# A change to a kernel

A Trainium2 kernel in raw Bass. Each change is traced through the code before it is run; then its result is given, and at the end why.

## The inputs

From the reference program:

~~~python
kernel_name = 'mk_gps_d1_gnn_r8_83e2a5'
~~~

The reference program's inputs, by name, type and shape:

~~~text
x: float32 [12500, 256]
src: int32 [200000]
dst: int32 [200000]
edge_weight: float32 [200000]
L0_gnn_weight: float32 [256, 256]
L0_mix_Wq: float32 [256, 256]
L0_mix_bq: float32 [256]
L0_mix_Wk: float32 [256, 256]
L0_mix_bk: float32 [256]
L0_mix_Wv: float32 [256, 256]
L0_mix_bv: float32 [256]
L0_mix_Wo: float32 [256, 256]
L0_mix_bo: float32 [256]
L0_mix_W1: float32 [256, 1024]
L0_mix_b1: float32 [1024]
L0_mix_W2: float32 [1024, 256]
L0_mix_b2: float32 [256]
L0_mix_ln1_g: float32 [256]
L0_mix_ln1_b: float32 [256]
L0_mix_ln2_g: float32 [256]
L0_mix_ln2_b: float32 [256]
L0_ffn_sW1: float32 [256, 256]
L0_ffn_sb1: float32 [256]
L0_ffn_sW2: float32 [256, 128]
L0_ffn_sb2: float32 [128]
L0_ffn_sW3: float32 [128, 256]
L0_ffn_sb3: float32 [256]
L0_ffn_eW1: float32 [4, 256, 128]
L0_ffn_eb1: float32 [4, 128]
L0_ffn_eW2: float32 [4, 128, 64]
L0_ffn_eb2: float32 [4, 64]
L0_ffn_eW3: float32 [4, 64, 256]
L0_ffn_eb3: float32 [4, 256]
L0_ffn_gW: float32 [256, 4]
L0_ffn_gb: float32 [4]
~~~

## The kernel

This version passes the check below. Parts that the changes do not touch are left out, as marked.

~~~python
from contextlib import ExitStack
import concourse.bass as bass
from concourse import mybir
ALU = mybir.AluOpType
ACT = mybir.ActivationFunctionType
AX = mybir.AxisListType
F32, BF16, I32 = mybir.dt.float32, mybir.dt.bfloat16, mybir.dt.int32
N, D, E = 12500, 256, 200000
T = 125
NT = N // T
P = 128
H2 = D // P
HEADS, DH = 8, 32
HPH = P // DH
# ... lines 15 to 18 left out
KVW = P + HPH
COLS = E // T
RB, ST = 10, 4
SUPER = RB * ST
SUPERS = COLS // SUPER
BLOCKS = COLS // RB
CAP = 36
RW = 2
ROW = CAP * RW
# ... lines 28 to 33 left out
REGION = SLOTS + 64
RECORDS = NT * REGION
ZEROS = REGION * RW // 4
TURN_A = 5
# ... lines 38 to 44 stand in the diff
class Steps:
    def __init__(self, engine, sem, base=0):
        self.engine, self.sem, self.base, self.n = engine, sem, base, 0
    def issue(self, instruction):
        self.n += 1
        instruction.then_inc(self.sem, 1)
    def settle(self):
        self.engine.wait_ge(self.sem, self.base + self.n)
    def then(self, instruction):
        self.issue(instruction)
        self.settle()
def build(nc, x, src, dst, edge_weight, Wg, Wq, bq, Wk, bk, Wv, bv, Wo, bo, W1, b1, W2, b2, g1, be1, g2, be2,
          sW1, sb1, sW2, sb2, sW3, sb3, eW1, eb1, eW2, eb2, eW3, eb3, gW, gb, out):
    ctx = ExitStack()
    with ctx:
        def sb(name, shape, dt=F32):
            return ctx.enter_context(nc.sbuf_tensor(name, shape, dt))
        def sem(name):
# ... lines 63 to 69 stand in the diff
        q_d = nc.dram_tensor("q_phi", [NT, P, H2 * T], F32, kind="Internal").ap()
        table_d = nc.dram_tensor("edge_table", [RECORDS, RW], F32, kind="Internal").ap()
        wg = sb("wg", [P, H2, D])
        wq, wk, wv, wo = (sb(n, [P, H2, D]) for n in ("wq", "wk", "wv", "wo"))
        w1 = sb("w1", [P, H2, FF])
        w2 = sb("w2", [P, FC, D])
        sw1 = sb("sw1", [P, H2, D])
        sw2 = sb("sw2", [P, H2, P])
        sw3 = sb("sw3", [P, D])
        ew1 = sb("ew1", [P, H2, NE, P])
        ew2 = sb("ew2", [P, NE, EH2])
        ew3 = sb("ew3", [EH2 + 1, NE, D])
        gw = sb("gw", [P, H2, NE])
        bqc, b1c = sb("bqc", [P, H2]), sb("b1c", [P, FC])
# ... lines 84 to 90 stand in the diff
        iota_s = sb("iota_s", [T, CAP])
        ones_b = sb("ones_b", [T, P], BF16)
        ones_c = sb("ones_c", [P, 1])
        before = sb("before", [T, T], BF16)
        upto = sb("upto", [T, T], BF16)
        iota_b = sb("iota_b", [T, NT], BF16)
        tiebreak = sb("tiebreak", [T, NE, NE])
        kvb = sb("kvb", [P, H2, KVW])
        late_i = sb("late", [T, 1], I32)
        zero_b = sb("zero_b", [T, P], BF16)
        acc_p = sb("acc", [P, NT, D])
        sb3x = sb("sb3x", [EH2 + 1, D])
        WORK = 54 * 1024 // 4
        GENERAL = 30 * 256
        work = sb("work", [P, WORK])
        acc_flat_p = acc_p[:, :, :].rearrange("p a b -> p (a b)")
        acc, acc_flat = acc_p[0:T, :, :], acc_flat_p[0:T]
        top = [0]
        def carve(shape, dt=F32, memory=work):
            words = 1
            for s in shape[1:]:
                words *= s
            words = words if dt != BF16 else -(-words // 2)
            a = memory[0:shape[0], top[0]:top[0] + words]
            top[0] += words
            assert top[0] <= memory.shape[1], top[0]
            if dt != F32:
                a = a.bitcast(dt)
            if len(shape) > 2:
                names = "abcd"[:len(shape) - 1]
                a = a.rearrange(f"p ({' '.join(names)}) -> p {' '.join(names)}",
                                **{k: s for k, s in zip(names, shape[1:])})
            return a
        src_i, dst_i = (carve([T, COLS], I32) for _ in range(2))
        wgt, grp, rel = (carve([T, COLS]) for _ in range(3))
        iota_i = carve([T, P], I32)
# ... lines 127 to 134 stand in the diff
        stage = [carve([NT, ROW + 1], F32, acc_flat) for _ in range(4)]
        row_i = [carve([NT, 1], I32, acc_flat) for _ in range(PER_TURN)]
# ... lines 137 to 143 stand in the diff
        region_i, full_i = (carve([NT, 1], I32, acc_flat) for _ in range(2))
        most = carve([NT, 4], F32, acc_flat)
        top[0] = 0
        qe, qr = (carve([P, H2 * T]) for _ in range(2))
# ... lines 148 to 150 left out
        rowbuf = [[carve([P, D], F32, acc_flat_p) for _ in range(CH)] for _ in range(2)]
# ... lines 152 to 158 left out
        xr, xo, mixed = ([carve([T, D], F32, acc_flat_p) for _ in range(2)] for _ in range(3))
        zr = carve([T, H2, HPH], F32, acc_flat_p)
        at, r1, x1, r2 = (carve([T, D], F32, acc_flat_p) for _ in range(4))
# ... lines 162 to 164 left out
        xs = [carve([T, D]) for _ in range(2)]
        res = [carve([T, D]) for _ in range(2)]
        yn = carve([T, D])
# ... lines 168 to 181 left out
        edge_row = carve([T, D])
        edge_i, edge_w, edge_f, edge_s = carve([T, 1], I32), carve([T, 1]), carve([T, 1]), carve([T, NT // SPAN])
        span_o = carve([T, NT // SPAN])
        assert top[0] <= GENERAL
# ... lines 186 to 199 stand in the diff
            "kb_made", "ke_made", "qe_made", "kphi_made", "qphi_made", "kv_added"))
        xn_stored = sems("xn_stored", TURN_A)
        sup_stored, q_stored = sems("sup_stored", 2), sems("q_stored", 2)
        kvb_made, fold_ps, v_step = sem("kvb_made"), sem("fold_ps"), sem("v_step")
        recs_in, landed, q_in, xr_in, xo_in = (sems("recs_in", 2), sems("landed", 8), sems("q_in", 2), sems("xr_in", 2),
                                               sems("xo_in", 2))
        mix_stored, out_stored = sems("mix_stored", 2), sems("out_stored", 2)
        at_ps, at_made, atT_ps, atT_made, wo_ps, r1_made, x1_made, rows_ps_T, x1T_made, h_ps, h_made, ff_ps, r2_made = (
            sem(n) for n in ("at_ps", "at_made", "atT_ps", "atT_made", "wo_ps", "r1_made", "x1_made", "rows_ps_T",
                             "x1T_made", "h_ps", "h_made", "ff_ps", "r2_made"))
        acc_made, gidx_made, eq_made, onehot_made, chunk_ps, agg_read = (sem(n) for n in (
            "acc_made", "gidx_made", "eq_made", "onehot_made", "chunk_ps", "agg_read"))
        yn_made, yT_made, s1_ps, e1_ps, l1_made, l2_ps, s2_made, l2_made, l3_ps, l3_read, gate_read, res_made = (
            sem(n) for n in ("yn_made", "yT_made", "s1_ps", "e1_ps", "l1_made", "l2_ps", "s2_made", "l2_made", "l3_ps",
                             "l3_read", "gate_read", "res_made"))
        logits_made, gexp_go, gexp_made = sem("logits_made"), sem("gexp_go"), sem("gexp_made")
        all_in, wide_made, edge_made, edge_in, wide_hot_made, wide_ps, wide_read, wide_step = (sem(n) for n in (
# ... lines 217 to 221 left out
        blocks = [(w[:, :, :], d.rearrange("(h p) n -> p h n", p=P)) for w, d in
                  ((wg, Wg), (wq, Wq), (wk, Wk), (wv, Wv), (wo, Wo), (w1, W1), (w2, W2), (sw1, sW1), (sw2, sW2), (gw, gW))]
        blocks += [(sw3[:, :], sW3), (ew2[:, :, :], eW2.rearrange("e p n -> p e n")),
                   (ew3[0:EH2, :, :], eW3.rearrange("e p n -> p e n")),
# ... lines 226 to 232 stand in the diff
        MAGIC = 12582912.0
        with nc.Block() as block:
            @block.sync
            def _(sp):
                for a, d in ((src_i, src), (dst_i, dst), (wgt, edge_weight)):
                    sp.dma_start(a, d.rearrange("(p c) -> p c", p=T)).then_inc(edges_in, 16)
                for a, d in blocks + broadcasts:
                    sp.dma_start(a, d).then_inc(loads, 16)
# ... lines 241 to 247 stand in the diff
                for j in range(TURN_A):
                    sp.sem_inc(xn_stored[j], 16)
                sp.wait_ge(loads, 16 * n_loads)
            @block.gpsimd
            def _(pool):
# ... lines 253 to 262 left out
                pool.iota(iota_s[:, :], pattern=[[1, CAP]], base=int(MARK), channel_multiplier=0,
                          allow_small_or_imprecise_dtypes=True).then_inc(pool_step, 1)
                pool.memset(kvb[:, :, :], 0.0).then_inc(pool_step, 1)
# ... lines 266 to 275 left out
                pool.affine_select(out=before[:, :], in_=ones_b[:, 0:T], compare_op=ALU.is_gt, fill=0.0, base=0,
                                   pattern=[[1, T]], channel_multiplier=-1).then_inc(pool_step, 1)
                pool.affine_select(out=upto[:, :], in_=ones_b[:, 0:T], compare_op=ALU.is_ge, fill=0.0, base=0,
# ... lines 279 to 282 left out
                pool.affine_select(out=before[:, :], in_=before[:, :], compare_op=ALU.not_equal, fill=MARK, base=0,
                                   pattern=[[-1, T]], channel_multiplier=1).then_inc(pool_step, 1)
                pool.affine_select(out=upto[:, :], in_=upto[:, :], compare_op=ALU.not_equal, fill=1.0 - MARK, base=0,
# ... lines 286 to 290 left out
            def _(dve):
                s = Steps(dve, dve_step)
                dve.wait_ge(made, 4)
                s.issue(dve.tensor_copy(iota_b[:, :], iota_i[:, 0:NT]))
                s.issue(dve.tensor_copy(row_i[0], region_i))
                s.issue(dve.memset(most, 0.0))
                dve.wait_ge(edges_in, 48)
                s.then(dve.tensor_scalar(grp, src_i, -float(T // 2), 1.0 / T, ALU.add, ALU.mult))
                s.then(dve.tensor_scalar(grp, grp, MAGIC, None, ALU.add))
                s.then(dve.tensor_scalar(grp, grp, -MAGIC, None, ALU.add))
                s.issue(dve.tensor_copy(grp_b, grp))
                s.then(dve.scalar_tensor_tensor(rel, grp, -float(T), src_i, ALU.mult, ALU.add))
                s.issue(dve.scalar_tensor_tensor(rec[:, :, 0], dst_i, float(1 << LOW), rel, ALU.mult, ALU.add))
                s.then(dve.tensor_copy(rec[:, :, 1], wgt))
        ranks = [banks[h][0:T, 0:ST * NT] for h in range(2)]
        groups = grp_b.rearrange("p (s k r) -> p s r k", s=SUPERS, k=ST)
        records = rec.rearrange("p (b r) w -> p b r w", r=RB)
        rows_ps = banks[2][0:NT, 0:ROW + 1]
        kv_sum = [banks[7][:, f * (P + 1):(f + 1) * (P + 1)] for f in range(H2)]
        def first_pass(engine, turn, **ends):
            turn(0, 0, packs=False)
            turn(0, 1)
            with engine.Fori(1, TURNS_A // 2 - 1) as a:
                for u in range(2):
                    turn(a, u)
            turn(TURNS_A // 2 - 1, 0)
            turn(TURNS_A // 2 - 1, 1, last=True)
        with nc.Block() as block:
            @block.sync
            def _(sp):
                def turn(a, u, packs=True, last=False):
                    i = 2 * a + u
                    for j in range(TURN_A):
                        t = TURN_A * i + j
                        sp.wait_ge(xn_made, t + 1)
                        sp.dma_start(xn_d[bass.ds(t * T, T), :], xn[j]).then_inc(xn_stored[j], 16)
                        if not last:
                            sp.dma_start(xt[j], x[bass.ds((t + TURN_A) * T, T), :]).then_inc(x_in[j], 16)
                    for j in range(TURN_A):
                        t, v = TURN_A * i + j, (TURN_A * u + j) % 2
                        sp.wait_ge(sup_read, t + 2)
                        sp.dma_start(support_d[bass.ds(t * T, T), :], sup[v]).then_inc(sup_stored[v], 16)
                        sp.wait_ge(qphi_made, t + 2)
                        sp.dma_start(q_d[bass.ds(t, 1)].rearrange("t p c -> (t p) c"), qphi[v]).then_inc(q_stored[v], 16)
                for j in range(TURN_A):
                    sp.dma_start(xt[j], x[j * T:(j + 1) * T, :]).then_inc(x_in[j], 16)
                first_pass(sp, turn)
                for v in range(2):
                    sp.wait_ge(sup_stored[v], 16 * (NT // 2) + 16)
                    sp.wait_ge(q_stored[v], 16 * (NT // 2) + 16)
                for j in range(TURN_A):
                    sp.wait_ge(xn_stored[j], 16 * TURNS_A + 16)
            @block.gpsimd
            def _(pool):
                with pool.Fori(0, BLOCKS // PER_TURN) as i:
                    for q in range(PER_TURN):
                        m = PER_TURN * i + q
# ... lines 348 to 350 left out
                        pool.sem_inc(pool_go, 1)
                        pool.indirect_dma_start(table_d, bass.IndirectOffsetOnAxis(row_i[q][:, 0:1], 0),
# ... lines 353 to 355 left out
            def _(pe):
                def turn_x(t, j):
                    pe.wait_ge(xn_made, t + 1)
# ... lines 359 to 373 stand in the diff
                    if not (isinstance(m, int) and m == 0):
                        pe.wait_ge(staged, m)
                    for r in range(RB):
                        mm = pe.matmul(rows_ps, hot_f[q % 2][:, r], packed[q % 2][:, r], start=r == 0, stop=r == RB - 1)
                    mm.then_inc(placed, 1)
                def pack_late(i, q):
                    if not (isinstance(i, int) and i == 1 and q == 0):
# ... lines 381 to 386 stand in the diff
                    mm.then_inc(kv_added, 1)
                def turn(a, u, packs=True, last=False):
                    i, q = 2 * a + u, 0
# ... lines 390 to 397 stand in the diff
                            pack_late(i, q)
# ... lines 399 to 411 stand in the diff
                            for f in range(H2):
                                mm = pe.matmul(banks[6][:, m * T:(m + 1) * T], wq[:, f, m * P:(m + 1) * P], rows_T[f],
                                               start=f == 0, stop=f == H2 - 1)
                        mm.then_inc(q_ps, 1)
                        if j < TURN_A - 1:
                            turn_x(t + 1, j + 1)
                        pe.wait_ge(sup_read, t + 1)
                        for f in range(H2):
                            mm = pe.matmul(banks[4][0:T, 0:D], rows_T[f], wg[:, f, :], start=f == 0, stop=f == H2 - 1)
                        mm.then_inc(sup_ps, 1)
                        if packs and SPREAD[j] > 1:
                            pack_late(i, q)
                            q += 1
                        if not last and j == TURN_A - 1:
                            turn_x(t + 1, 0)
                pe.matmul(banks[7][:, 0:3 * P], zero_b[:, :], zero_b[:, :].unsqueeze(1).to_broadcast([T, 3, P]),
                          start=True, stop=False, skip_group_check=True)
# ... lines 429 to 431 left out
                for q in range(PER_TURN + 1):
                    pack_late(TURNS_A, q)
                pe.wait_ge(late_ready, 1)
                pe.matmul(banks[0][0:1, 0:1], most[:, 3:4], ones_c[0:NT, :], start=True, stop=True).then_inc(late_ps, 1)
                for m in range(FC):
                    for f in range(H2):
                        mm = pe.matmul(banks[1][:, m:m + 1], w1[:, f, m * P:(m + 1) * P], b2c[:, f:f + 1], start=f == 0,
                                       stop=f == H2 - 1)
# ... lines 440 to 452 stand in the diff
                        act.wait_ge(scattered, 16 * m - 32)
                        act.wait_ge(late_step, m - 2)
                        act.wait_ge(row_made, m - 2)
                    act.copy(stage[q % 4], rows_ps).then_inc(staged, 1)
                def evict_late(i, q):
                    if not (isinstance(i, int) and i == 1 and q == 0):
                        evict(PER_TURN * (i - 1) + q - 1, (q - 1) % PER_TURN)
                def turn(a, u, packs=True, last=False):
# ... lines 461 to 471 stand in the diff
                        act.activation(kr, kb, ACT.Relu).then_inc(ke_made, 1)
                        if packs:
                            evict_late(i, q)
                            q += 1
                        act.wait_ge(q_ps, t + 1)
                        act.wait_ge(qphi_made, t + 1)
                        for m in range(H2):
                            act.activation(qe[:, m * T:(m + 1) * T], banks[6][:, m * T:(m + 1) * T], ACT.Exp,
                                           bias=bqc[:, m:m + 1])
                        for m in range(H2):
                            mm = act.activation(qr[:, m * T:(m + 1) * T], banks[6][:, m * T:(m + 1) * T], ACT.Relu,
                                                bias=bqc[:, m:m + 1])
# ... lines 484 to 489 stand in the diff
                        act.wait_ge(sup_stored[v], 16 * (TURN_A * a + (TURN_A * u + j) // 2) + 16)
                        act.wait_ge(sup_ps, t + 1)
                        act.copy(sup[v], banks[4][0:T, 0:D]).then_inc(sup_read, 1)
                        if second:
                            evict_late(i, q)
# ... lines 495 to 504 stand in the diff
                evict_late(TURNS_A, PER_TURN)
            @block.vector
            def _(dve):
                def row_moments(a, i, j):
                    dve.wait_ge(x_in[j], 16 * i + 16)
                    a.then(dve.bn_stats(stats6[:, j, :], xt[j]))
                    dve.sem_inc(gate, 1)
                    a.issue(dve.bn_aggr(mean_var[:, j, :], stats6[:, j, :]))
                def normalise_rows(a, i):
                    a.settle()
                    a.then(dve.tensor_scalar(var4, mean_var[:, :, 1], LN_EPS, None, ALU.add))
                    a.then(dve.tensor_scalar(t4.bitcast(I32), var4.bitcast(I32), 1, None, ALU.logical_shift_right))
                    a.then(dve.tensor_scalar(rstd4.bitcast(I32), t4.bitcast(I32), -1.0, float(0x5F3759DF), ALU.mult,
                                             ALU.add))
                    for _ in range(3):
                        a.then(dve.tensor_tensor(t4, rstd4, rstd4, ALU.mult))
# ... lines 521 to 539 stand in the diff
                    dve.tensor_tensor(most[:, 0:1], most[:, 0:1], stage[q % 4][:, ROW:ROW + 1], ALU.max).then_inc(late_step, 1)
                    if not (isinstance(m, int) and m < PER_TURN):
                        dve.wait_ge(scattered, 16 * m + 32 - 16 * (PER_TURN - 1))
                    dve.wait_ge(row_made, m + 1)
                    dve.scalar_tensor_tensor(row_i[(q + 1) % PER_TURN], row_i[q], stage[q % 4][:, ROW:ROW + 1], full_i,
                                             ALU.add, ALU.min).then_inc(row_made, 1)
                def place_block(m, u, q):
# ... lines 547 to 553 stand in the diff
                        next_row(m - 2, (q - 2) % PER_TURN)
                    dve.wait_ge(place_made, m + 2)
                    if not (isinstance(m, int) and m < 2):
                        dve.wait_ge(placed, m - 1)
                    dve.tensor_tensor(packed[q % 2][:, :, 0:ROW].rearrange("p r (s w) -> p r s w", w=RW),
                                      place.unsqueeze(3).to_broadcast([T, RB, CAP, RW]),
                                      records[:, bass.ds(m, 1)].rearrange("p b r w -> p (b r) w").unsqueeze(2)
                                      .to_broadcast([T, RB, CAP, RW]), ALU.mult).then_inc(packed_made, 1)
                def turn(p, u, packs=True, last=False):
                    i, q = 2 * p + u, 0
# ... lines 564 to 600 stand in the diff
                        dve.scalar_tensor_tensor(qphi[v], qe, 1.0, qr, ALU.min, ALU.add).then_inc(qphi_made, 1)
                        if packs and SPREAD[j] > 1:
                            place_block(PER_TURN * (i - 1) + q, 1 - u, q)
                            q += 1
# ... lines 605 to 619 stand in the diff
                next_row(BLOCKS - 1, PER_TURN - 1)
                s = Steps(dve, flag_step)
                dve.wait_ge(late_step, BLOCKS + 1)
                dve.wait_ge(row_made, BLOCKS + 1)
                s.issue(dve.tensor_scalar(most[:, 1:2], most[:, 0:1], float(CAP), None, ALU.is_gt))
                s.then(dve.tensor_tensor(most[:, 2:3], row_i[0], region_i, ALU.subtract))
                s.then(dve.scalar_tensor_tensor(most[:, 3:4], most[:, 2:3], float(SLOTS), most[:, 1:2], ALU.is_gt, ALU.add))
                dve.sem_inc(late_ready, 1)
                dve.wait_ge(late_ps, 1)
                s.then(dve.tensor_scalar(late_i[0:1, :], banks[0][0:1, 0:1], 1.0, None, ALU.min))
                dve.wait_ge(fold_ps, 1)
                s.then(dve.tensor_tensor(b1c[:, :], b1c[:, :], banks[1][:, 0:FC], ALU.subtract))
                dve.wait_ge(kv_added, NT + 1)
# ... lines 633 to 640 stand in the diff
        def real(t):
            return not isinstance(t, int) or 0 <= t < NT
        def need(engine, semaphore, value):
            if not (isinstance(value, int) and value <= 0):
# ... lines 645 to 653 left out
        agg = [banks[h][0:T, 0:D] for h in range(2)]
        ff_ps_rows, xT_cols, yT_cols = banks[2][0:T, 0:D], banks[2][:, 0:H2 * T], banks[2][:, H2 * T:2 * H2 * T]
        wo_rows, shared_ps = banks[5][0:T, 0:D], banks[5][0:T, 0:D]
        s1_cols, s2_cols, e_cols = banks[5][:, 0:H2 * T], banks[5][:, 0:T], banks[6]
        expert_ps = [banks[6 + e // 2][0:T, e % 2 * D:(e % 2 + 1) * D] for e in range(NE)]
        attn, atT_cols = banks[7][0:T, 0:H2 * KVW], banks[7][:, 0:H2 * T]
        logits_rows = banks[7][0:T, 0:NE]
        mv_mean = [mean_var3[:, c, 0:1] for c in range(3)]
        rstd = [root3[:, c:c + 1] for c in range(3)]
        def store_result(sp, t, h, count):
            sp.wait_ge(res_made, count)
            sp.dma_start(out[bass.ds(t * T, T), :], res[h]).then_inc(out_stored[h], 16)
# ... lines 666 to 693 left out
        def first_hidden(act, n):
            act.wait_ge(s1_ps, n + 1)
            for m in range(H2):
                act.activation(s1T[:, m, :], s1_cols[:, m * T:(m + 1) * T], ACT.Relu, bias=sb1c[:, m:m + 1])
            act.wait_ge(e1_ps, n + 1)
            for e in range(NE):
                mm = act.activation(e1T[:, e, :], e_cols[:, e * T:(e + 1) * T], ACT.Relu, bias=eb1c[:, e:e + 1])
            mm.then_inc(l1_made, 1)
        def second_hidden(act, n):
            act.wait_ge(l2_ps, n + 1)
            need(act, l3_ps, n)
            act.activation(s2T, s2_cols, ACT.Relu, bias=sb2c[:, 0:1]).then_inc(s2_made, 1)
            for e in range(NE):
                mm = act.activation(e2T[0:EH2, e, :], e_cols[0:EH2, e * T:(e + 1) * T], ACT.Relu, bias=eb2c[:, e:e + 1])
# ... lines 708 to 711 left out
        def row_stats(s, dve, c, source):
            s.then(dve.bn_stats(stats3[:, c, :], source))
            dve.sem_inc(gate, 1)
            s.issue(dve.bn_aggr(mean_var3[:, c, :], stats3[:, c, :]))
        def roots(s, dve, between):
            s.settle()
            s.then(dve.tensor_scalar(var3, mean_var3[:, :, 1], LN_EPS, None, ALU.add))
# ... lines 719 to 729 left out
        def normal_rows(s, dve, n, h):
            dve.tensor_scalar(yn, xs[h], mv_mean[2], rstd[2], ALU.subtract, ALU.mult).then_inc(yn_made, 1)
        def largest(s, dve):
            s.issue(dve.tensor_reduce(gstat[:, 0:1], logit, AX.X, ALU.max))
        def ask_exp(s, dve):
            s.settle()
            dve.tensor_scalar(soft, logit, gstat[:, 0:1], None, ALU.subtract).then_inc(gexp_go, 1)
# ... lines 737 to 743 left out
        def route_first(s, dve, n):
            dve.wait_ge(logits_made, n + 1)
            dve.tensor_tensor(logit, logits_rows, gbr[:, :], ALU.add).then_inc(gate_read, 1)
# ... lines 747 to 769 left out
        def combine(s, dve, n, h, use):
# ... lines 771 to 778 left out
            dve.sem_inc(l3_read, 1)
            dve.sem_inc(res_made, 1)
        with nc.Block() as block:
            @block.sync
            def _(sp):
                regions = table_d.rearrange("(t n) w -> t n w", n=REGION)
                def step(k, i, h):
# ... lines 786 to 790 left out
                    if real(k + 4):
                        need(sp, at_ps, k + 3)
                        sp.dma_start(qT[h], q_d[bass.ds(k + 4, 1)].rearrange("t p c -> (t p) c")).then_inc(q_in[h], 16)
                    if real(k + 2):
                        need(sp, r1_made, k + 1)
                        sp.dma_start(xr[h], xn_d[bass.ds((k + 2) * T, T), :]).then_inc(xr_in[h], 16)
                    if real(k + 1):
                        need(sp, acc_made, k)
                        sp.dma_start(xo[1 - h], x[bass.ds((k + 1) * T, T), :]).then_inc(xo_in[1 - h], 16)
                    if real(k):
                        sp.wait_ge(acc_made, k + 1)
                        sp.dma_start(mix_d[bass.ds(k * T, T), :], mixed[h]).then_inc(mix_stored[h], 16)
# ... lines 803 to 809 left out
            def _(pool):
                def gathers(g, i, h):
                    for q in range(4):
# ... lines 813 to 815 left out
                        pool.sem_inc(pool_go, 1)
# ... lines 817 to 826 left out
            def _(pe):
# ... lines 828 to 920 left out
                pe.wait_ge(kvb_made, 4 * HPH)
                pipeline(pe, step)
            @block.scalar
            def _(act):
                def scale(k, h, chunks):
                    if not real(k + 1):
                        return
                    for c in chunks:
# ... lines 929 to 931 left out
                        act.activation(onehot[1 - h][c], equal[:, c, :], ACT.Copy,
                                       scale=recs[1 - h][:, c, 1:2]).then_inc(onehot_made, 1)
                def hidden(t, half):
# ... lines 935 to 937 left out
                    for m in range(half * FC // 2, (half + 1) * FC // 2):
                        mm = act.activation(hT[:, m, :], banks[3 + half][:, m % 4 * T:(m % 4 + 1) * T], ACT.Relu,
                                            bias=b1c[:, m:m + 1])
                    if half:
                        mm.then_inc(h_made, 1)
                def step(k, i, h):
                    if real(k + 1) or real(k - 1):
                        act.wait_ge(rows_ps_T, k + 2)
                    if real(k + 1):
                        act.copy(x1T, xT_cols).then_inc(x1T_made, 1)
                    if real(k - 1):
                        act.copy(yT, yT_cols).then_inc(yT_made, 1)
# ... lines 950 to 956 left out
                    if real(k + 2):
                        act.wait_ge(atT_ps, k + 3)
                        act.copy(atT, atT_cols).then_inc(atT_made, 1)
# ... lines 960 to 966 left out
            def _(dve):
# ... lines 968 to 977 left out
                def edge_sums(s, k, h):
                    dve.wait_ge(chunk_ps, CH * k + CH)
                    dve.wait_ge(acc_made, k + 1)
                    dve.tensor_tensor(xs[h], agg[h], mixed[h], ALU.add).then_inc(agg_read, 1)
# ... lines 982 to 994 left out
                def step(s, k, i, h):
# ... lines 996 to 1004 left out
                    if more:
                        s.then(dve.scalar_tensor_tensor(r1, r1, mv_mean[0], rows["g1r"][:, :], ALU.subtract, ALU.mult))
                        dve.scalar_tensor_tensor(x1, r1, rstd[0], rows["be1r"][:, :], ALU.mult, ALU.add).then_inc(x1_made, 1)
# ... lines 1008 to 1012 left out
                    if real(k):
                        s.then(dve.scalar_tensor_tensor(r2, r2, mv_mean[1], rows["g2r"][:, :], ALU.subtract, ALU.mult))
                        need(dve, mix_stored[h], 16 * i)
                        dve.scalar_tensor_tensor(mixed[h], r2, rstd[1], xo[h], ALU.mult, ALU.add).then_inc(acc_made, 1)
# ... lines 1017 to 1023 left out
                        s.issue(dve.tensor_tensor(xr[h], xr[h], rows["bor"][:, :], ALU.add))
                    if more:
                        dve.wait_ge(xo_in[1 - h], 16 * nxt + 16)
                        s.issue(dve.tensor_tensor(xo[1 - h], xo[1 - h], rows["be2r"][:, :], ALU.add))
# ... lines 1028 to 1031 left out
                    if more:
# ... lines 1033 to 1035 left out
                        dve.tensor_tensor(r2, ff_ps_rows, x1, ALU.add).then_inc(r2_made, 1)
# ... lines 1037 to 1040 left out
                    if real(k + 2):
                        dve.wait_ge(wo_ps, k + 3)
                        s.settle()
                        dve.tensor_tensor(r1, wo_rows, xr[h], ALU.add).then_inc(r1_made, 1)
# ... lines 1045 to 1052 left out
                front.issue(dve.tensor_tensor(rows["be1r"][:, :], rows["be1r"][:, :], rows["b2r"][:, :], ALU.add))
# ... lines 1054 to 1066 left out
        with nc.Block() as block:
# ... lines 1068 to 1079 left out
            def _(pool):
                with pool.If(pool.value_load(late_i[0:1, 0:1], min_val=0, max_val=1) > 0):
# ... lines 1082 to 1085 left out
                    with pool.Fori(0, COLS) as c:
                        pool.wait_ge(edge_made, c + 1)
                        pool.sem_inc(pool_go, 1)
# ... lines 1089 to 1115 left out
            def _(act):
                with act.If(act.value_load(late_i[0:1, 0:1], min_val=0, max_val=1) > 0):
                    with act.Fori(NT, 2 * NT) as n:
                        act.wait_ge(rows_ps_T, n + 3)
                        act.copy(yT, yT_cols).then_inc(yT_made, 1)
# ... lines 1121 to 1125 left out
            def _(dve):
                with dve.If(dve.value_load(late_i[0:1, 0:1], min_val=0, max_val=1) > 0):
                    dve.wait_ge(all_in, 64)
                    dve.wait_ge(wide_made, 2)
                    with dve.Fori(0, COLS) as c:
                        w = Steps(dve, wide_step, 4 * c)
                        dve.sem_inc(gate, 1)
# ... lines 1133 to 1136 left out
                        dve.sem_inc(edge_made, 1)
                        w.then(dve.tensor_scalar(edge_s, span_o, edge_f[:, 0:1], -1.0, ALU.subtract, ALU.mult))
                        for k in range(NT // SPAN):
                            n = NT // SPAN * c + k
                            dve.tensor_scalar(wide_hot, wide, edge_s[:, k:k + 1], edge_w[:, 0:1], ALU.is_equal,
                                              ALU.mult).then_inc(wide_hot_made, 1)
# ... lines 1143 to 1148 left out
                    with dve.Fori(0, NT // 2) as i:
                        s = Steps(dve, v_step, steps_done[0] + LATE_STEPS * i)
                        for h in range(2):
                            t = 2 * i + h
                            n = NT + t
                            dve.tensor_copy(xs[h], acc_flat[:, bass.ds(t * D, D)]).then_inc(agg_read, 1)
# ... lines 1155 to 1188 left out
~~~

## The check

Each version is built for the chip and then run in the instruction-level simulator with its race detector on. The run must end, and the outputs must be finite and agree with the reference within bounds. A version can fail by a data race, a semaphore race, a deadlock, NaN or inf, wrong values, a read of memory that it has not written, or a refusal by the build. The simulator fills memory that was never written with NaN and refuses most reads of bytes that still belong to an earlier tile.

## Change 1, to the kernel above

~~~diff
--- before.py
+++ after.py
@@ -38,7 +38,7 @@
 TURNS_A = NT // TURN_A
 PER_TURN = 2 * ST
 SPREAD = (2, 2, 2, 1, 1)
-A_FRONT, A_STEPS = 25, 25
+A_FRONT, A_STEPS = 26, 26
 STEPS, LATE_STEPS = 48, 70
 assert SUPERS == 2 * TURNS_A and RB == 2 * TURN_A and sum(SPREAD) == PER_TURN and COLS * T == E
 assert RECORDS < 1 << 24 and NT * T == N
@@ -63,7 +63,9 @@
             return ctx.enter_context(nc.semaphore(name))
         def sems(name, n):
             return [sem(f"{name}{i}") for i in range(n)]
-        banks = [ctx.enter_context(nc.psum_tensor(f"bank{i}", [P, 512], F32)) for i in range(8)]
+        both = ctx.enter_context(nc.psum_tensor("bank01", [P, 2, 512], F32))
+        banks = [both[:, h, :] for h in range(2)]
+        banks += [ctx.enter_context(nc.psum_tensor(f"bank{i}", [P, 512], F32)) for i in range(2, 8)]
         support_d = nc.dram_tensor("support_rows", [N, D], F32, kind="Internal").ap()
         xn_d = nc.dram_tensor("xn_rows", [N, D], F32, kind="Internal").ap()
         mix_d = nc.dram_tensor("mixed_rows", [N, D], F32, kind="Internal").ap()
@@ -84,7 +86,7 @@
         sb1c, sb2c = sb("sb1c", [P, H2]), sb("sb2c", [P, 1])
         eb1c, eb2c = sb("eb1c", [P, NE]), sb("eb2c", [EH2, NE])
         b2c = sb("b2c", [P, H2])
-        rows = {n: sb(n, [T, D]) for n in ("bkr", "bvr", "bor", "g1r", "be1r", "b2r", "g2r", "be2r")}
+        rows = {n: sb(n, [P if n == "bvr" else T, D]) for n in ("bkr", "bvr", "bor", "g1r", "be1r", "b2r", "g2r", "be2r")}
         gbr = sb("gbr", [T, NE])
         ident = sb("ident", [P, P])
         iota_n = sb("iota_n", [P, T])
@@ -127,8 +129,8 @@
         top[0] = 0
         rec = carve([T, COLS, RW], F32, acc_flat)
         grp_b = carve([T, COLS], BF16, acc_flat)
-        hot = [[carve([T, RB, ST, NT], BF16, acc_flat) for _ in range(2)] for _ in range(2)]
-        slot = [[carve([T, RB, ST], F32, acc_flat) for _ in range(2)] for _ in range(2)]
+        hot = [carve([T, RB, 2, ST, NT], BF16, acc_flat) for _ in range(2)]
+        slot = [carve([T, RB, 2, ST], F32, acc_flat) for _ in range(2)]
         hot_f = [carve([T, RB, NT], F32, acc_flat) for _ in range(2)]
         place = carve([T, RB, CAP], F32, acc_flat)
         packed = [carve([T, RB, ROW + 1], F32, acc_flat) for _ in range(2)]
@@ -137,7 +139,7 @@
         xt, xn = ([carve([T, D], F32, acc_flat) for _ in range(TURN_A)] for _ in range(2))
         sup = [carve([T, D], F32, acc_flat) for _ in range(2)]
         stats6, mean_var = carve([T, TURN_A, 6], F32, acc_flat), carve([T, TURN_A, 2], F32, acc_flat)
-        var4, rstd4, t4 = (carve([T, TURN_A], F32, acc_flat) for _ in range(3))
+        var4, rstd4, t4, shift4 = (carve([T, TURN_A], F32, acc_flat) for _ in range(4))
         kb, ke, kr, kphi = (carve([T, D], F32, acc_flat) for _ in range(4))
         vt = carve([T, H2, P + 1], F32, acc_flat)
         zeros = carve([NT, ZEROS], F32, acc_flat)
@@ -186,14 +188,14 @@
         gate = sem("gate")
         loads, made, pool_step, edges_in = sem("loads"), sem("made"), sem("pool_step"), sem("edges_in")
         dve_step, cleared = sem("dve_step"), sem("cleared")
-        hot_made, rank_ps, rank_read = sems("hot_made", 2), sems("rank_ps", 2), sems("rank_read", 2)
+        hot_made, rank_ps, rank_read = sem("hot_made"), sem("rank_ps"), sem("rank_read")
         place_made, packed_made, cast_made, placed, staged = (sem(n) for n in (
             "place_made", "packed_made", "cast_made", "placed", "staged"))
         row_made, scattered, pool_go = sem("row_made"), sem("scattered"), sem("pool_go")
         late_step, late_ps, late_ready, flag_step = (sem(n) for n in (
             "late_step", "late_ps", "late_ready", "flag_step"))
         x_in = sems("x_in", TURN_A)
-        a_step, xn_made, xT_ps, xnT_made = (sem(n) for n in ("a_step", "xn_made", "xT_ps", "xnT_made"))
+        a_step, norms_made, xn_made, xT_ps, xnT_made = (sem(n) for n in ("a_step", "norms_made", "xn_made", "xT_ps", "xnT_made"))
         sup_ps, kv_ps, q_ps, sup_read, kv_read = (sem(n) for n in (
             "sup_ps", "kv_ps", "q_ps", "sup_read", "kv_read"))
         kb_made, ke_made, qe_made, kphi_made, qphi_made, kv_added = (sem(n) for n in (
@@ -226,7 +228,7 @@
                    (ew3[EH2:EH2 + 1, :, :], eb3.rearrange("(a e) n -> a e n", a=1)),
                    (sb3x[EH2:EH2 + 1, :], sb3.rearrange("(a n) -> a n", a=1))]
         blocks += [(ew1[:, :, e, :], eW1[e].rearrange("(h p) n -> p h n", p=P)) for e in range(NE)]
-        broadcasts = [(rows[n][:, :], d.partition_broadcast(T)) for n, d in
+        broadcasts = [(rows[n][:, :], d.partition_broadcast(P if n == "bvr" else T)) for n, d in
                       (("bkr", bk), ("bvr", bv), ("bor", bo), ("g1r", g1), ("be1r", be1), ("b2r", b2), ("g2r", g2),
                        ("be2r", be2))] + [(gbr[:, :], gb.partition_broadcast(T))]
         n_loads = len(columns) + len(blocks) + len(broadcasts)
@@ -241,7 +243,7 @@
                 with nc.allow_non_contiguous_dma(reason="bias columns, once"):
                     for a, d in columns:
                         sp.dma_start(a, d).then_inc(loads, 16)
-                for s, n in ((rank_read[0], 1), (rank_read[1], 1), (kphi_made, 1), (qphi_made, 1), (sup_read, 1),
+                for s, n in ((rank_read, 1), (kphi_made, 1), (qphi_made, 1), (sup_read, 1),
                              (kv_read, 1), (kv_added, 1), (sup_stored[0], 16), (sup_stored[1], 16), (q_stored[0], 16),
                              (q_stored[1], 16), (place_made, 1), (row_made, 1), (late_step, 1), (wide_read, 1)):
                     sp.sem_inc(s, n)
@@ -359,15 +361,17 @@
                     for f in range(H2):
                         mm = pe.transpose(banks[3][:, f * T:(f + 1) * T], xn[j][:, f * P:(f + 1) * P], ident[0:T, 0:T])
                     mm.then_inc(xT_ps, 1)
-                def rank(i, u, r, h):
+                def rank(i, u, r):
                     n = RB * i + r
-                    pe.wait_ge(rank_read[h], n + 1)
-                    if r:
-                        pe.matmul(ranks[h], upto[:, :], hot[u][h][:, r - 1].rearrange("p k b -> p (k b)"), start=False,
+                    pe.wait_ge(rank_read, n + 1)
+                    for h in range(2 if r else 0):
+                        pe.matmul(ranks[h], upto[:, :], hot[u][:, r - 1, h].rearrange("p k b -> p (k b)"), start=False,
                                   stop=False, skip_group_check=True)
-                    pe.wait_ge(hot_made[h], n + 1)
-                    pe.matmul(ranks[h], before[:, :], hot[u][h][:, r].rearrange("p k b -> p (k b)"), start=r == 0,
-                              stop=False, skip_group_check=True).then_inc(rank_ps[h], 1)
+                    pe.wait_ge(hot_made, n + 1)
+                    for h in range(2):
+                        mm = pe.matmul(ranks[h], before[:, :], hot[u][:, r, h].rearrange("p k b -> p (k b)"),
+                                       start=r == 0, stop=False, skip_group_check=True)
+                    mm.then_inc(rank_ps, 1)
                 def pack(m, q):
                     pe.wait_ge(packed_made, m + 1)
                     pe.wait_ge(cast_made, m + 1)
@@ -381,6 +385,7 @@
                         pack(PER_TURN * (i - 1) + q - 1, (q - 1) % PER_TURN)
                 def add_keys(t):
                     pe.wait_ge(kphi_made, t + 2)
+                    pe.wait_ge(kv_read, t + 2)
                     for f in range(H2):
                         mm = pe.matmul(kv_sum[f], kphi[:, f * P:(f + 1) * P], vt[:, f, :], start=False, stop=False,
                                        skip_group_check=True)
@@ -390,8 +395,7 @@
                     for j in range(TURN_A):
                         t, v = TURN_A * i + j, (TURN_A * u + j) % 2
                         rows_T = [xnT[v][:, f * T:(f + 1) * T] for f in range(H2)]
-                        for h in range(2):
-                            rank(i, u, 2 * j, h)
+                        rank(i, u, 2 * j)
                         if packs or j:
                             add_keys(t - 1)
                         if packs:
@@ -399,13 +403,14 @@
                             q += 1
                         pe.wait_ge(xnT_made, t + 1)
                         pe.wait_ge(kv_read, t + 1)
+                        if packs or j:
+                            pe.wait_ge(kb_made, t)
                         for n, w in enumerate((wk, wv)):
                             for f in range(H2):
                                 mm = pe.matmul(banks[5][0:T, n * D:(n + 1) * D], rows_T[f], w[:, f, :], start=f == 0,
                                                stop=f == H2 - 1)
                         mm.then_inc(kv_ps, 1)
-                        for h in range(2):
-                            rank(i, u, 2 * j + 1, h)
+                        rank(i, u, 2 * j + 1)
                         if packs or j:
                             pe.wait_ge(qe_made, t)
                         for m in range(H2):
@@ -440,13 +445,20 @@
                 mm.then_inc(fold_ps, 1)
             @block.scalar
             def _(act):
+                def normal_x(i, j):
+                    act.wait_ge(norms_made, i + 1)
+                    act.wait_ge(xn_stored[j], 16 * i + 16)
+                    if not (isinstance(i, int) and i == 0):
+                        act.wait_ge(xT_ps, TURN_A * (i - 1) + j + 1)
+                    act.activation(xn[j], xt[j], ACT.Identity, bias=shift4[:, j:j + 1], scale=rstd4[:, j:j + 1]
+                                   ).then_inc(xn_made, 1)
                 def copy_x(t, v):
                     act.wait_ge(xT_ps, t + 1)
                     act.copy(xnT[v], banks[3][:, 0:H2 * T]).then_inc(xnT_made, 1)
                 def cast(m, u, q):
                     if not (isinstance(m, int) and m < 2):
                         act.wait_ge(placed, m - 1)
-                    act.copy(hot_f[q % 2], hot[u][q // ST][:, :, q % ST]).then_inc(cast_made, 1)
+                    act.copy(hot_f[q % 2], hot[u][:, :, q // ST, q % ST]).then_inc(cast_made, 1)
                 def evict(m, q):
                     act.wait_ge(placed, m + 1)
                     if not (isinstance(m, int) and m < 4):
@@ -461,11 +473,15 @@
                     i, q = 2 * a + u, 0
                     for j in range(TURN_A):
                         t, v = TURN_A * i + j, (TURN_A * u + j) % 2
+                        if j < TURN_A - 1:
+                            normal_x(i, j + 1)
                         if packs:
                             if j == 0:
-                                for h in range(2):
-                                    act.wait_ge(hot_made[h], RB * i)
+                                act.wait_ge(hot_made, RB * i)
                             cast(PER_TURN * (i - 1) + q, 1 - u, q)
+                        act.wait_ge(kv_ps, t + 1)
+                        act.wait_ge(kv_added, t + 1)
+                        act.copy(vt[:, :, 0:P], banks[5][0:T, D:2 * D].rearrange("p (f c) -> p f c", f=H2)).then_inc(kv_read, 1)
                         act.wait_ge(kb_made, t + 1)
                         act.wait_ge(kphi_made, t + 1)
                         act.activation(ke, kb, ACT.Exp)
@@ -484,6 +500,8 @@
                         mm.then_inc(qe_made, 1)
                         if j < TURN_A - 1:
                             copy_x(t + 1, 1 - v)
+                        elif not last:
+                            normal_x(i + 1, 0)
                         second = packs and SPREAD[j] > 1
                         if second:
                             cast(PER_TURN * (i - 1) + q, 1 - u, q)
@@ -495,10 +513,10 @@
                             q += 1
                         if not last and j == TURN_A - 1:
                             copy_x(t + 1, 1 - v)
+                normal_x(0, 0)
                 copy_x(0, 0)
                 first_pass(act, turn)
-                for h in range(2):
-                    act.wait_ge(hot_made[h], RB * TURNS_A)
+                act.wait_ge(hot_made, RB * TURNS_A)
                 for q in range(PER_TURN):
                     cast(PER_TURN * (TURNS_A - 1) + q, 1, q)
                     evict_late(TURNS_A, q)
@@ -521,19 +539,18 @@
                         a.then(dve.tensor_tensor(t4, t4, var4, ALU.mult))
                         a.then(dve.tensor_scalar(t4, t4, -0.5, 1.5, ALU.mult, ALU.add))
                         a.then(dve.tensor_tensor(rstd4, rstd4, t4, ALU.mult))
-                    for j in range(TURN_A):
-                        dve.wait_ge(xn_stored[j], 16 * i + 16)
-                        dve.tensor_scalar(xn[j], xt[j], mean_var[:, j, 0:1], rstd4[:, j:j + 1], ALU.subtract,
-                                          ALU.mult).then_inc(xn_made, 1)
-                def mark(i, u, r, h):
-                    dve.tensor_tensor(hot[u][h][:, r], groups[:, bass.ds(2 * i + h, 1), r, :].rearrange("p s k -> p (s k)")
-                                      .unsqueeze(2).to_broadcast([T, ST, NT]),
-                                      iota_b[:, :].unsqueeze(1).to_broadcast([T, ST, NT]), ALU.is_equal
-                                      ).then_inc(hot_made[h], 1)
-                def rank(i, u, r, h):
-                    dve.wait_ge(rank_ps[h], RB * i + r + 1)
-                    dve.tensor_reduce(slot[u][h][:, r], ranks[h].rearrange("p (k b) -> p k b", k=ST), AX.X,
-                                      ALU.max).then_inc(rank_read[h], 1)
+                    a.issue(dve.scalar_tensor_tensor(shift4, mean_var[:, :, 0], -1.0, rstd4, ALU.mult, ALU.mult))
+                    a.settle()
+                    dve.sem_inc(norms_made, 1)
+                def mark(i, u, r):
+                    dve.tensor_tensor(hot[u][:, r], groups[:, bass.ds(2 * i, 2), r, :].unsqueeze(3)
+                                      .to_broadcast([T, 2, ST, NT]),
+                                      iota_b[:, :].unsqueeze(1).unsqueeze(1).to_broadcast([T, 2, ST, NT]), ALU.is_equal
+                                      ).then_inc(hot_made, 1)
+                def rank(i, u, r):
+                    dve.wait_ge(rank_ps, RB * i + r + 1)
+                    dve.tensor_reduce(slot[u][:, r], both[0:T, :, 0:ST * NT].rearrange("p h (k b) -> p h k b", k=ST), AX.X,
+                                      ALU.max).then_inc(rank_read, 1)
                 def next_row(m, q):
                     dve.wait_ge(staged, m + 1)
                     dve.wait_ge(late_step, m + 1)
@@ -547,7 +564,7 @@
                     h, k = q // ST, q % ST
                     if not (isinstance(m, int) and m == 0):
                         dve.wait_ge(packed_made, m)
-                    dve.tensor_tensor(place, slot[u][h][:, :, k].unsqueeze(2).to_broadcast([T, RB, CAP]),
+                    dve.tensor_tensor(place, slot[u][:, :, h, k].unsqueeze(2).to_broadcast([T, RB, CAP]),
                                       iota_s[:, :].unsqueeze(1).to_broadcast([T, RB, CAP]), ALU.is_equal
                                       ).then_inc(place_made, 1)
                     if not (isinstance(m, int) and m < 2):
@@ -564,37 +581,30 @@
                     a = Steps(dve, a_step, A_FRONT + A_STEPS * i)
                     for j in range(TURN_A):
                         t, v = TURN_A * i + j, (TURN_A * u + j) % 2
-                        for h in range(2):
-                            rank(i, u, 2 * j, h)
-                            mark(i, u, 2 * j + 1, h)
+                        rank(i, u, 2 * j)
+                        mark(i, u, 2 * j + 1)
                         if packs:
                             if j == 0:
-                                for h in range(2):
-                                    dve.wait_ge(rank_read[h], RB * i + 1)
+                                dve.wait_ge(rank_read, RB * i + 1)
                             place_block(PER_TURN * (i - 1) + q, 1 - u, q)
                             q += 1
                         dve.wait_ge(kv_ps, t + 1)
                         if packs or j:
                             dve.wait_ge(ke_made, t)
                         dve.tensor_tensor(kb, banks[5][0:T, 0:D], rows["bkr"][:, :], ALU.add).then_inc(kb_made, 1)
-                        dve.wait_ge(kv_added, t + 1)
-                        dve.tensor_tensor(vt[:, :, 0:P], banks[5][0:T, D:2 * D].rearrange("p (f c) -> p f c", f=H2),
-                                          rows["bvr"][:, :].rearrange("p (f c) -> p f c", f=H2), ALU.add).then_inc(kv_read, 1)
                         if not last:
                             row_moments(a, i + 1, j)
                             if j == TURN_A - 1:
-                                dve.wait_ge(xT_ps, t + 1)
                                 normalise_rows(a, i + 1)
-                        for h in range(2):
-                            rank(i, u, 2 * j + 1, h)
-                            if j < TURN_A - 1:
-                                mark(i, u, 2 * j + 2, h)
-                            elif not last:
-                                if packs:
-                                    dve.wait_ge(cast_made, PER_TURN * i)
-                                mark(i + 1, 1 - u, 0, h)
+                        rank(i, u, 2 * j + 1)
+                        if j < TURN_A - 1:
+                            mark(i, u, 2 * j + 2)
+                        elif not last:
+                            if packs:
+                                dve.wait_ge(cast_made, PER_TURN * i)
+                            mark(i + 1, 1 - u, 0)
                         dve.wait_ge(ke_made, t + 1)
-                        dve.wait_ge(kv_read, t + 2)
+                        dve.wait_ge(kv_added, t + 1)
                         dve.scalar_tensor_tensor(kphi, ke, 1.0, kr, ALU.min, ALU.add).then_inc(kphi_made, 1)
                         dve.wait_ge(qe_made, t + 1)
                         dve.wait_ge(q_stored[v], 16 * (TURN_A * p + (TURN_A * u + j) // 2) + 16)
@@ -605,15 +615,13 @@
                     assert last or a.n == A_STEPS, a.n
                 dve.memset(vt[:, :, P:P + 1], 1.0)
                 a = Steps(dve, a_step)
-                for h in range(2):
-                    mark(0, 0, 0, h)
+                mark(0, 0, 0)
                 for j in range(TURN_A):
                     row_moments(a, 0, j)
                 normalise_rows(a, 0)
                 assert a.n == A_FRONT, a.n
                 first_pass(dve, turn)
-                for h in range(2):
-                    dve.wait_ge(rank_read[h], RB * TURNS_A + 1)
+                dve.wait_ge(rank_read, RB * TURNS_A + 1)
                 for q in range(PER_TURN):
                     place_block(PER_TURN * (TURNS_A - 1) + q, 1, q)
                 next_row(BLOCKS - 2, PER_TURN - 2)
@@ -633,8 +641,14 @@
                 for f in range(H2):
                     for h in range(HPH):
                         q = slice(h * DH, (h + 1) * DH)
-                        dve.tensor_copy(kvb[q, f, q], kv_sum[f][q, q]).then_inc(kvb_made, 1)
                         dve.tensor_copy(kvb[q, f, P + h:P + h + 1], kv_sum[f][q, P:P + 1]).then_inc(kvb_made, 1)
+                dve.wait_ge(kvb_made, 2 * HPH)
+                for f in range(H2):
+                    for h in range(HPH):
+                        q = slice(h * DH, (h + 1) * DH)
+                        dve.scalar_tensor_tensor(kvb[q, f, q], rows["bvr"][q, f * P + h * DH:f * P + (h + 1) * DH],
+                                                 kvb[q, f, P + h:P + h + 1], kv_sum[f][q, q], ALU.mult, ALU.add
+                                                 ).then_inc(kvb_made, 1)
         FIRST, LAST = -4, NT + 2
         LOOP = range(2, NT - 4)
         steps_done = [0]
~~~

### Trace

1. Hunks in order.
 - `A_FRONT, A_STEPS` go from 25 to 26.
 - PSUM banks 0 and 1 become one tensor `both`, and `banks[0:2]` are views of it.
 - `rows["bvr"]` grows to P partitions, and its broadcast load follows.
 - `hot` and `slot` gain an inner half axis; `shift4` is new.
 - `hot_made`, `rank_ps` and `rank_read` become single semaphores, and `norms_made` is new. The initial increments follow.
 - PE: `rank` handles both halves. `add_keys` waits on `kv_read`, and the kv matmuls wait on `kb_made`.
 - ACT: `normal_x` writes `xn`, `cast` is reindexed, and ACT now writes `vt` from bank 5.
 - DVE: `shift4` replaces the `xn` writes, `mark` and `rank` are merged, and the `vt` write and an `xT_ps` wait go away.
 - Tail: `bvr` is folded into `kvb`.

2. Step count. `row_moments` counts 2 per tile, so 10. `normalise_rows` counts 3 + 3·4 = 15, plus one for `shift4`, which makes 16. The total is 26, so both asserts hold. `a.settle()` precedes `dve.sem_inc(norms_made, 1)`, so the increment follows completion of `shift4` and `rstd4`.

3. Merged ranks. `both[0:T, :, 0:ST * NT]` is [125, 2, 400], split into [125, 2, 4, 100] and reduced to [125, 2, 4], the shape of `slot[u][:, r]`. PE writes each half into its own bank. For n = 0, `rank_read` is 1 from the initial increment. For n = 7, PE needs 8, which means 7 reads are done. For n = 199 it needs 200. The increment sits on the h = 1 `before` matmul, and the Trainium skill's TensorE page says matmuls complete in program order, so both banks are covered. This closes.

4. `mark` and `cast`. `groups[:, ds(2i, 2), r, :]` is [125, 2, 4], with i = 19 reaching supers 38 and 39 of 40. The output is [125, 2, 4, 100]. `cast` reads `[:, :, q // ST, q % ST]`, which is [125, 10, 100]. Before `mark(i + 1, 1 - u, 0)`, DVE waits for `cast_made` at 8·i, which is all casts through turn i. ACT waits for `hot_made` at 10·i, which covers turns 0 to i−1. Both close.

5. Normalisation arithmetic. `shift4 = (mean * -1) * rstd4`, and Identity gives `rstd * x - mean * rstd`, which is the old value. Can DVE overwrite `shift4` while ACT still reads it? In tile 4 of turn i, DVE first passes `kv_ps` at t+1. That needs `xnT_made` at t+1, then `xT_ps`, then `xn_made` at t+1, so `normal_x(i, 4)` has completed. The removed `xT_ps` wait is not missed here. `normal_x` itself waits on `xn_stored[j]` and on `xT_ps` at 5(i−1)+j+1 before rewriting `xn[j]`.

6. Bank 5 after the kv matmuls. DVE reads columns 0:D for `kb` once `kv_ps` is t+1 and `ke_made` is t. ACT reads D:2D for `vt` once `kv_ps` and `kv_added` are t+1. Nothing orders the two reads. The Trainium skill's PSUM page counts two engines reading one bank and quadrant at the same time as a collision. That is possible on some timings, and whether the check reports a read against a read is not stated. PE's next write is closed by `kv_read` and `kb_made`.

7. Does the new pace of `xn_made` fit its consumers? Previously DVE wrote all five `xn[j]` of a turn at once, before that turn began. Now ACT writes `xn[0]` before turn 0, and each tile j < 4 begins with `normal_x(i, j + 1)`. Counts on ACT in turn 0:
 - before `first_pass`: `xn_made` reaches 1;
 - start of tile 0: 2;
 - start of tile 1: 3;
 - start of tile 2: 4;
 - start of tile 3: 5, if ACT gets there.

8. SP's order in the unchanged `turn`. Its first loop over j = 0..4 does `sp.wait_ge(xn_made, t + 1)`, so it needs 1, 2, 3, 4 and 5 in sequence. Only after that loop does the second loop store `sup[v]` and `qphi[v]`. No `sup_stored` increment from a store of turn 0 can exist until `xn_made` is 5.

9. ACT in tile 2 of turn 0: a = 0, u = 0, j = 2, v = 0. The line `act.wait_ge(sup_stored[v], 16 * (TURN_A * a + (TURN_A * u + j) // 2) + 16)` asks for 16·(0 + 1) + 16 = 32. The prologue gives `sup_stored[0]` 16. Tile 0 asks for 16 and passes. Tile 1 uses `sup_stored[1]` at 16 and passes. Tile 2 needs one real store, that of tile 0. SP is parked at `xn_made >= 5`, while the count is 4. The fifth increment comes from `normal_x(0, 4)`, which stands at the start of tile 3, behind this wait on the same ACT queue.

10. Can another path break the circle? The only `xn_made` increment left is inside `normal_x`; DVE's was removed. `sup_stored[0]` rises only through SP's stores and the one prologue increment. The `elif not last: normal_x(i + 1, 0)` call runs only at j = 4. DVE meets the same block in tile 2: `dve.wait_ge(q_stored[v], ...)` asks `q_stored[0]` for 32, and that store also sits in SP's second loop. The old code had `xn_made` at 5 before the turn, so this circle did not exist. Timing cannot open it.

11. Tail fold. Eight copies of the key sums bring `kvb_made` to 8, and `dve.wait_ge(kvb_made, 2 * HPH)` meets 8. Eight more updates bring it to 16, the 4·HPH that PE waits for. The value bias times the key sum restores what adding `bvr` to every row gave. `bvr` is now loaded on 128 partitions, so slices such as `rows["bvr"][96:128, ...]` are filled. This part is sound.

12. Weighing. The bank 5 overlap depends on timing and on how a read against a read is treated. The circle of steps 7 to 10 holds on every schedule, in the third tile of the first turn: ACT waits for `sup_stored[0]` at 32, SP waits for `xn_made` at 5, and that fifth increment is queued behind ACT's wait. The forecast is a hang.

Verdict before the run: it deadlocks (chance of passing: 3 in 100).

### Result

The version failed with a data race.

~~~text
PsumBankConflict: PSUM bank conflict (core 0): Activation READ(bank5) and the earlier DVE READ(bank5) both use PSUM bank 5, partitions 0-31, and nothing orders them: the earlier instruction is DVE instruction #41 and engine Activation is only synchronized with DVE instructions through #38.
Prior Instruction I-3762 : DVE TensorTensor wait:S[kv_ps]>=1 out=[dt.float32@acc_set+19412:[[25600, 125], [1, 256]]] in=[dt.float32@bank5_set:[[512, 125], [1, 256]], dt.float32@bkr_set:[[256, 125], [1, 256]]] op=AluOpType.add  update:S[kb_made]++1
Current Instruction I-2513 : ACT TensorCopy wait:S[kv_added]>=1 out=[dt.float32@acc_set+20436:[[25600, 125], [129, 2], [1, 128]]] in=[dt.float32@bank5_set+256:[[512, 125], [1, 256]]]  update:S[kv_read]++1
~~~

## Trying a fix

Step 6 found this overlap: DVE #41 reads `bank5` for `kb`, while Activation, synchronized only through #38, reads `bank5_set+256` for `vt`. The first `kb_made` must precede that copy. Steps 7 to 10 also hold, so SP must store each tile's results before awaiting the next `xn_made`.

~~~diff
--- before.py
+++ after.py
@@ -329,5 +329,4 @@
                         if not last:
                             sp.dma_start(xt[j], x[bass.ds((t + TURN_A) * T, T), :]).then_inc(x_in[j], 16)
-                    for j in range(TURN_A):
                         t, v = TURN_A * i + j, (TURN_A * u + j) % 2
                         sp.wait_ge(sup_read, t + 2)
@@ -482,6 +481,6 @@
                         act.wait_ge(kv_ps, t + 1)
                         act.wait_ge(kv_added, t + 1)
+                        act.wait_ge(kb_made, t + 1)
                         act.copy(vt[:, :, 0:P], banks[5][0:T, D:2 * D].rearrange("p (f c) -> p f c", f=H2)).then_inc(kv_read, 1)
-                        act.wait_ge(kb_made, t + 1)
                         act.wait_ge(kphi_made, t + 1)
                         act.activation(ke, kb, ACT.Exp)
~~~

`kb_made` at t+1 puts the `vt` read after DVE's read, and PE's wait on `kv_read` orders the next `kb` read. SP now stores tile 0 after `xn_made` reaches 1, so tile 2 gets 32 on both stored semaphores. The risk is a new circle through `x_in[j]`, but it needs only stores of tile j-1, whose inputs are complete without DVE's tile j. Left-out lines and untested `normal_x` remain smaller risks. Chance of passing: 84 in 100.

The patched version passed the check.

The run confirms that the two hunks together pass; no run tested either alone, and the patched version was not run on a chip. The patch cures the race, giving up the overlap of the `vt` copy with the `kb` add. PE's `pe.wait_ge(kb_made, t)` is now redundant. Two words are too strong: for "must precede", DVE could wait for the copy instead; for "SP must store", all five `normal_x` calls before the turn would also do.

## Why change 1 failed

The deciding rule is in both the message and the Trainium skill's PSUM page: two engines may not access one bank and quadrant at once, reads against reads included, even at disjoint columns. Before the change both reads stood on DVE's queue, and `xn_made` reached 5 before the turn.

A chip would be exposed: the page reports that ScalarE reads overlapping VectorE reads on one bank and quadrant raised the collision error on every execute measured, and that colliding readers mostly get wrong data.

The trace in hindsight. Step 6 found the pair but left it at "whether the check reports a read against a read is not stated". The PSUM page that it cited includes reads against reads, so the pair deserved to be counted as a likely failure. Step 12 then set it aside as dependent on timing. The race detector asks only whether something orders the two, and the printed waits show that nothing does, from the first tile. Ranking by order of execution would have put it before tile 2.

The circle of steps 7 to 10 recounts correctly. That hang was not run, since the race stopped the version first. The patched version does not have it, because SP now stores tile 0's `sup` and `qphi` before it waits for `xn_made` at 2.

To carry over. When one of two accesses to a PSUM bank moves to another engine and the two share a quadrant, check that a wait, or a chain of waits through other engines, orders them, even for two reads at disjoint columns. Rank an unordered pair in the first tile ahead of a hang in a later one.
